# A change to a kernel

A Trainium2 kernel in raw Bass. Each change is traced through the code before it is run; then its result is given, and at the end why.

## The inputs

The reference program's inputs, by name, type and shape:

~~~text
x: float32 [8, 256, 320]
ctx_768: float32 [8, 77, 192]
L0_xattn_Wq: float32 [320, 320]
L0_xattn_Wk: float32 [192, 320]
L0_xattn_Wv: float32 [192, 320]
L0_xattn_Wq_ca: float32 [4, 320]
L0_xattn_Wk_ca: float32 [192, 320]
L0_xattn_Wv_ca: float32 [192, 320]
L0_xattn_Wout: float32 [320, 320]
L0_xattn_b_out: float32 [320]
L1_xattn_Wq: float32 [320, 320]
L1_xattn_Wk: float32 [192, 320]
L1_xattn_Wv: float32 [192, 320]
L1_xattn_Wo: float32 [320, 320]
L1_xattn_bo: float32 [320]
~~~

## The kernel

This version passes the check below. Parts that the changes do not touch are left out, as marked.

~~~python
import concourse.bass as bass
from concourse import mybir
from contextlib import ExitStack
import numpy as np
B, SQ, H = 8, 256, 320
CTX, CAD, T = 77, 192, 4
QT = SQ // 128
CK = CAD // 2
HEADS0, D0, KEYS0 = 8, 40, CTX - T
HEADS1, D1, KEYS1 = 20, 16, CTX
HG0 = [3, 3, 2]
G0 = [h * D0 for h in HG0]
CCOL = HEADS0 * CAD
NC = CCOL // 128
PAIRS = HEADS0 // 2
HT = HEADS0 * T
SCALE0, SCALE1 = float(D0) ** -0.5, float(D1) ** -0.5
CA_ROW = 96
STACK = 9
WQ0C, WOC, WQ1C = H + CA_ROW - G0[2] + HT, 384, 384
KB, XK = 220, HEADS0 * (D0 + 1) + 24
HEADS_OF_TILE = [[0, 2, 4], [1, 3, 5], [6, 7]]
STRIPS1 = [(t, s) for t in range(3) for s in range(4)]
SLOTS, LAST = B + 2, B - 1
KT0 = 3 * WQ0C
def offsets(sizes):
    return [sum(sizes[:i]) for i in range(len(sizes))]
GO0, HO0 = offsets(G0), offsets(HG0)
SMALL = {"ident": 128, "head0": 3, "head8k": 24, "head8v": 24, "head96": HEADS0, "par": 2, "bias1": 3}
def job_order():
    out = []
    def jobs(batch, name, *idx):
        out.extend((name, i, batch) for i in (idx or (0,)))
    for i in range(SLOTS):
        b, c, d, e = i, i - 1, i - 2, i - 3
        s1, s2, s3, s4 = b < B, 0 <= c < B, 0 <= d < B, 0 <= e < B
# ... lines 37 to 42 left out
        if s3:
            jobs(d, "M1")
        if s2 and not s1:
            jobs(c, "S2")
# ... lines 47 to 110 left out
JOB = job_order()
# ... lines 112 to 139 left out
def xattn_kernel(nc, t):
    f32, f32r, bf16 = mybir.dt.float32, mybir.dt.float32r, mybir.dt.bfloat16
    ALU, ACT, AX = mybir.AluOpType, mybir.ActivationFunctionType, mybir.AxisListType.X
    es = ExitStack()
    with es:
        def sb(name, shape, dt=f32):
            return es.enter_context(nc.sbuf_tensor(name, shape, dt))
        def sem(name):
            return es.enter_context(nc.semaphore(name))
        def flat(buf):
            return buf if len(buf.shape) == 2 else buf[:, :, :].rearrange("p a n -> p (a n)")
# ... lines 151 to 168 left out
        ca = sb("ca", [3 * HT, B, CAD], f32r)
        xt = [sb(f"xt{i}", [128, 3, SQ]) for i in range(2)]
        xhi, xlo = sb("xhi", [128, 3, SQ], f32r), sb("xlo", [128, 2, SQ], f32r)
        x1hi, x1lo = xhi, xlo
# ... lines 173 to 197 left out
        def inside(buf, at=0, n=H):
            return buf[0:CK, at:at + 2 * n].rearrange("p (j n) -> p j n", j=2)
        kp1flat = flat(kp1)
        enc = flat(u1)[0:CK, 0:2 * B * CTX].rearrange("p (j b k) -> p j b k", j=2, b=B)
        wk0, wv0, wk1 = inside(v1, 3 * PAIRS * 128), inside(flat(atu1)), inside(flat(q1), 0, WQ1C)
        ca_whole = kp1flat[0:3 * HT, 0:B * CAD]
        wkca, wvca = (inside(kp1flat, B * CAD + 2 * H * i) for i in range(2))
        wv1 = inside(flat(rb1))
        wq0t = v1[0:120, 0:3 * PAIRS * 128].rearrange("p (g n) -> p g n", g=3)
        wq0w = prob[:, 0:3 * WQ0C].rearrange("p (g n) -> p g n", g=3)
        wo0w, wq1w, wo1w = (flat(x1all)[:, a:a + n].rearrange("p (g n) -> p g n", g=3)
                            for a, n in ((0, 3 * WOC), (3 * WOC, 3 * WQ1C), (0, 3 * H)))
        kt0lo = prob[0:120, KT0:KT0 + 3 * B * KEYS0].rearrange("p (b g k) -> p b g k", g=3, b=B)
        sel_whole = flat(uc)[:, 0:6 * KEYS1]
        k2bd, v2bd = u0, atu0
        v2whi = flat(at1hi).rearrange("p (a n) -> p a n", a=2)
        v2wlo = flat(at0lo).rearrange("p (a n) -> p a n", a=2)
        spare = flat(xkeys)
        vz, onez = spare[0:KEYS1, 0:HEADS1 * 32], spare[0:KEYS1, HEADS1 * 32:HEADS1 * 32 + 64]
        whole, rden = u0[:, 0:3, :], flat(uc).rearrange("p (k q) -> p k q", q=SQ)
        lasthi, lastlo = at0hi, at0lo
        bank = [es.enter_context(nc.psum_tensor(f"bank{i}", [128, 512], f32)) for i in range(8)]
        def dram(name, shape):
            return nc.dram_tensor(name, shape, f32, kind="Internal").ap()
        k_d, q_d = dram("k0_scratch", (120, 2, B, 3 * KEYS0)), dram("q0_scratch", (120, 2, 3 * SQ))
        klo_d = dram("k0lo_scratch", (120, B, 3 * KEYS0))
        v_d = dram("v2w_scratch", (B, HT, 2, WOC))
        u0_d, u0b_d, u1_d = dram("u0_scratch", (128, 3 * SQ)), dram("u0b_scratch", (128, SQ)), dram("u1_scratch", (4, 5, D1, SQ))
        r0_d, r1_d, rc_d = dram("rec0_scratch", (2, 4 * SQ)), dram("rec1_scratch", (4, 5 * SQ)), dram("recc_scratch", (2, PAIRS * CAD))
        full = [sem(f"bank{i}_full") for i in range(8)]
        free = [sem(f"bank{i}_drained") for i in range(8)]
        enc_in, wk0_in, wv0_in, wkca_in, wk1_in, wv1_in, wq0t_in = (
            sem(n) for n in ("enc_loaded", "wk0_loaded", "wv0_loaded", "wkca_loaded", "wk1_loaded", "wv1_loaded", "wq0t_loaded"))
        wq0_in, wq1_in, wo0_in, wo1_in = (sem(n) for n in ("wq0_loaded", "wq1_loaded", "wo0_loaded", "wo1_loaded"))
        ca_in, small_in, sel_in, expand_in = (sem(n) for n in ("ca_loaded", "small_loaded", "sel_loaded", "expand_loaded"))
        whi_ready, wlo_ready, sel_ready = sem("weights_high_ready"), sem("weights_low_ready"), sem("sel_ready")
        ca_hi, ca_split = sem("ca_high"), sem("ca_split")
        khi_ready, k2v2_masked = sem("k0_high_ready"), sem("k2_v2_masked")
        v2whi_ready = sem("v2w_high_ready")
        pool_init, dve_init, k_st, v2w_st = sem("pool_buffers_initialised"), sem("dve_buffers_initialised"), sem("k0_stored"), sem("v2w_stored")
        xt_in, xkeys_in, at0u_in, at1u_in = sem("xt_loaded"), sem("xkeys_loaded"), sem("at0_loaded"), sem("at1_loaded")
        k0s_in = [sem(f"k0s{i}_loaded") for i in range(2)]
        xhi_ready, xlo_ready, x1hi_ready, x1lo_ready = (sem(n) for n in ("xhi_ready", "xlo_ready", "x1hi_ready", "x1lo_ready"))
        kbd0_ready, cast_ready = sem("kbd0_ready"), sem("cast_ready")
        g_hi, g_copied, q0hi_ready, q0hi2_ready = sem("g_high"), sem("g_copied"), sem("q0hi_ready"), sem("q0hi2_ready")
        q_st, q0s_in, mtc_in = sem("q0_stored"), sem("q0_stack_loaded"), sem("mtc_placed")
        den0_in, den1_in, denc_in = (sem(n) for n in ("den0_gathered", "den1_gathered", "denc_gathered"))
        rec0_ready, rec1_ready, recc_ready = (sem(n) for n in ("rec0_ready", "rec1_ready", "recc_ready"))
        rec0_st, rec1_st, recc_st = (sem(n) for n in ("rec0_stored", "rec1_stored", "recc_stored"))
        rb0_in, rb1_in, rbc_in = (sem(n) for n in ("rb0_spread", "rb1_spread", "rbc_spread"))
        at0_ready, u0_st, u1_st = (sem(n) for n in ("at0_normalised", "u0_stored", "u1_stored"))
        at0hi_ready, at0lo_ready, at1hi_ready, at1lo_ready = (sem(n) for n in ("at0hi_ready", "at0lo_ready", "at1hi_ready", "at1lo_ready"))
        at1_step = sem("at1_normalised")
        v2w_in, hsc_ready = sem("v2w_loaded"), sem("hsc_ready")
        xlo_step, x1lo_step, at1lo_step, at0lo_zero = (sem(n) for n in ("xlo_step", "x1lo_step", "at1lo_step", "at0lo_zeroed"))
        soft2, e2_ready, p2_ready = sem("soft2_step"), sem("e2_ready"), sem("p2_ready")
        m_rounded, m_split = sem("negm1_rounded"), sem("negm1_split")
        vz_clear, vz_ready = sem("vz_cleared"), sem("vz_ready")
        lasthi_ready, lastlo_ready = sem("last_high_ready"), sem("last_low_ready")
        ex_hi, out_st = sem("expanded_high"), sem("out_stored")
        def is_full(eng, name, i, batch):
            n = JOB[name, i, batch]
            eng.wait_ge(full[n % 8], n // 8 + 1)
        def drained(eng, name, batch, *idx):
            for i in idx:
                n = JOB[name, i, batch]
                eng.wait_ge(free[n % 8], n // 8 + 1)
        def ps_of(name, i, batch):
            return bank[JOB[name, i, batch] % 8]
        def free_of(name, i, batch):
            return free[JOB[name, i, batch] % 8]
        def full_of(name, i, batch):
            return full[JOB[name, i, batch] % 8]
        enc2_in = sem("enc_second_half_loaded")
        ones_ready = sem("ones_ready")
        block = es.enter_context(nc.Block())
        @block.sync
        def _(sp):
            def load_xt(b):
                sp.dma_start(xt[b % 2][:, :, :], t["xt"][b]).then_inc(xt_in, 16)
            def load_xkeys(b):
                sp.dma_start(flat(xkeys), t["xkeys"][b]).then_inc(xkeys_in, 16)
            def load_k0s(b):
                sp.dma_start(k0s[b % 2][0:2 * D0, :, :].bitcast(f32).rearrange("p (h g) k -> p h (g k)", g=3),
                             k_d.rearrange("(h d) v b n -> (d v) b h n", d=D0)[:, b]).then_inc(k0s_in[b % 2], 16)
                sp.dma_start(k0s[b % 2][2 * D0:3 * D0, :, :].bitcast(f32).rearrange("p (h g) k -> p h (g k)", g=3),
                             klo_d.rearrange("(h d) b n -> d b h n", d=D0)[:, b]).then_inc(k0s_in[b % 2], 16)
            def weight(dst, name, done):
                sp.dma_start(dst, t[name].rearrange("(j p) n -> p j n", p=CK)).then_inc(done, 16)
            def load_enc(half):
                n = 4 * CTX
                sp.dma_start(enc[:, :, 4 * half:4 * half + 4, :].rearrange("p j b k -> p j (b k)"),
                             t["enc"].rearrange("(j p) n -> p j n", p=CK)[:, :, n * half:n * half + n]).then_inc((enc_in, enc2_in)[half], 16)
            weight(wk0, "wk0", wk0_in)
            load_enc(0)
            load_enc(1)
            load_xt(0)
            sp.dma_start(wq0w, t["wq0"]).then_inc(wq0_in, 16)
            sp.dma_start(small[:, :], t["small"]).then_inc(small_in, 16)
            sp.dma_start(ca_whole, t["ca"]).then_inc(ca_in, 16)
            weight(wv0, "wv0", wv0_in)
            weight(wkca, "wkca", wkca_in)
            weight(wvca, "wvca", wkca_in)
            sp.dma_start(wo0w, t["wo0"]).then_inc(wo0_in, 16)
            sp.dma_start(wq0t, t["wq0t"]).then_inc(wq0t_in, 16)
            drained(sp, "K0", 0, *range(6))
            for dst, part in ((k_d[:, 0], kt0hi[:, :, :, :].bitcast(f32)), (k_d[:, 1], kt0hi[:, :, :, :].bitcast(f32)), (klo_d, kt0lo)):
                sp.dma_start(dst.rearrange("r b n -> r (b n)"), part.rearrange("p b g k -> p (b g k)")).then_inc(k_st, 16)
            for i in range(SLOTS):
                b, c, d, e = i, i - 1, i - 2, i - 3
                s1, s2, s3, s4 = b < B, 0 <= c < B, 0 <= d < B, 0 <= e < B
                def load_rows1():
                    sp.wait_ge(u1_st, 64 * (d + 1))
                    if d:
                        sp.wait_ge(at1lo_ready, d)
                    rows = u1_d.rearrange("s j d q -> (s j d) q")
                    sp.dma_start(atu1[:, 0:2, :], rows[0:256].rearrange("(a p) q -> p a q", p=128)).then_inc(at1u_in, 16)
                    for odd in range(2):
                        sp.dma_start(atu1[64 * odd:64 * odd + 64, 2, :], rows[256:320]).then_inc(at1u_in, 16)
                def spread_reciprocals1():
                    sp.wait_ge(rec1_st, 16 * (d + 1))
                    if d:
                        sp.wait_ge(at1hi_ready, d)
                    heads = r1_d.rearrange("s (j q) -> (s j) q", q=SQ)
                    for k in range(2):
                        sp.dma_start(rb1[:, k, :], heads[8 * k:8 * k + 8].unsqueeze(1).to_broadcast([8, D1, SQ])).then_inc(rb1_in, 16)
                    for odd in range(2):
                        sp.dma_start(rb1[64 * odd:64 * odd + 64, 2, :], heads[16:20].unsqueeze(1).to_broadcast([4, D1, SQ])).then_inc(rb1_in, 16)
                def store_out(n):
                    drained(sp, *(("OUT", n, 0, 1) if n < LAST else ("OUL", n, 0, 1, 2)))
                    sp.dma_start(t["out"][n], x1[n % 3]).then_inc(out_st, 16)
                def load_v2w(n):
                    sp.dma_start(wo0[96:128, :, 2, :].bitcast(f32), v_d[n]).then_inc(v2w_in, 16)
                def store_channel_reciprocals(n):
                    sp.wait_ge(recc_ready, n + 1)
                    sp.dma_start(rc_d.rearrange("e n -> (e n)").rearrange("(p n) -> p n", p=32), recc[:, :]).then_inc(recc_st, 16)
                def spread_channel_reciprocals(n):
                    sp.wait_ge(recc_st, 16 * (n + 1))
                    for odd in range(2):
                        sp.dma_start(rbc[64 * odd:64 * odd + 48, :, :].rearrange("p a c -> p (a c)"),
                                     rc_d[odd].unsqueeze(0).to_broadcast([48, PAIRS * CAD])).then_inc(rbc_in, 16)
                if s2 and s1:
                    if c == 0:
                        sp.wait_ge(v2w_st, 32)
                    load_v2w(c)
                if s2 and s1:
                    store_channel_reciprocals(c)
                    spread_channel_reciprocals(c)
                if s1:
                    drained(sp, "Q", b, 0, 1)
                    sp.dma_start(q_d.rearrange("r v n -> r (v n)"), q0[:, :, :, :].bitcast(f32).rearrange("p v g q -> p (v g q)")).then_inc(q_st, 16)
                if i == 0:
                    sp.wait_ge(dve_init, 1)
                    sp.wait_ge(k_st, 48)
                    load_k0s(0)
                if s1:
                    sp.wait_ge(q_st, 16 * (b + 1))
                    rows = q_d.rearrange("(h d) v n -> (d v) h n", d=D0)
                    sp.dma_start(q0s[0:2 * D0, :, :].bitcast(f32).rearrange("p (h g) q -> p h (g q)", g=3), rows).then_inc(q0s_in, 16)
                    rows = q_d[:, 0].rearrange("(h d) n -> d h n", d=D0)
                    sp.dma_start(q0s[2 * D0:3 * D0, :, :].bitcast(f32).rearrange("p (h g) q -> p h (g q)", g=3), rows).then_inc(q0s_in, 16)
                if s1:
                    drained(sp, "M0", b, 0)
                    sp.dma_start(q0s[120:121, :, :].bitcast(f32), mt0[:, :].bitcast(f32)).then_inc(q0s_in, 16)
                    sp.dma_start(cast[96:97, :].bitcast(f32), mtc[:, :].bitcast(f32)).then_inc(mtc_in, 16)
                if i == 0:
                    load_xt(1)
                    load_xkeys(0)
                    weight(wv1, "wv1", wv1_in)
                    sp.dma_start(sel_whole, t["sel"]).then_inc(sel_in, 16)
                    weight(wk1, "wk1", wk1_in)
                    sp.dma_start(wq1w, t["wq1"]).then_inc(wq1_in, 16)
                    sp.dma_start(flat(expand), t["expand"]).then_inc(expand_in, 16)
                if s3 and d < LAST:
                    drained(sp, "PV1", d, 0, 1, 2)
                    for s in range(4):
                        sp.dma_start(u1_d[s].rearrange("j d q -> d j q"), u1[32 * s:32 * s + D1, :, :]).then_inc(u1_st, 16)
                if s1 and b:
                    load_xkeys(b)
                if s3 and d < LAST:
                    sp.wait_ge(rec1_ready, d + 1)
                    sp.dma_start(r1_d.rearrange("s n -> (s n)").rearrange("(p n) -> p n", p=64), rec1[:, :]).then_inc(rec1_st, 16)
                    if s1:
                        load_rows1()
                        spread_reciprocals1()
                    else:
                        spread_reciprocals1()
                        load_rows1()
                if s2 and b + 1 < B:
                    drained(sp, "O", c, 0, 1, 2)
                    load_xt(b + 1)
                if i == 0:
                    drained(sp, "V2W", 0, 0, 1)
                    for v, src in enumerate((v2whi.bitcast(f32), v2wlo.bitcast(f32))):
                        sp.dma_start(v_d.rearrange("(a b) r v n -> (b r) a v n", a=2)[:, :, v, :], src).then_inc(v2w_st, 16)
                    sp.wait_ge(whi_ready, 2)
                    sp.wait_ge(wlo_ready, 2)
                    sp.dma_start(wo1w, t["wo1"]).then_inc(wo1_in, 16)
                if s1:
                    drained(sp, "PV0", b, 0, 1)
                    sp.dma_start(u0_d, u0[:, 0:3, :].rearrange("p j q -> p (j q)")).then_inc(u0_st, 16)
                    sp.dma_start(u0b_d, u0[:, 3, :]).then_inc(u0_st, 16)
                    if b == LAST:
                        load_v2w(b)
                if b + 1 < B:
                    load_k0s(b + 1)
                if s4 and b != LAST:
                    store_out(e)
                if s1:
                    sp.wait_ge(rec0_ready, b + 1)
                    sp.dma_start(r0_d.rearrange("e n -> (e n)").rearrange("(p n) -> p n", p=32), rec0[:, :]).then_inc(rec0_st, 16)
                    sp.wait_ge(u0_st, 32 * (b + 1))
                    if b:
                        sp.wait_ge(at0lo_ready, b)
                    rows = u0_d.rearrange("r (j q) -> (r j) q", q=SQ)
                    for odd in range(2):
                        sp.dma_start(atu0[0:120, odd, :], rows[192 * odd:192 * odd + 120]).then_inc(at0u_in, 16)
                    sp.dma_start(atu0[0:80, 2, :], u0b_d.rearrange("(o r) q -> r o q", o=2)[0:D0]).then_inc(at0u_in, 16)
                    if b == LAST:
                        store_channel_reciprocals(b)
                        spread_channel_reciprocals(b)
                    sp.wait_ge(rec0_st, 16 * (b + 1))
                    for odd in range(2):
                        sp.dma_start(rb0[0:120, odd, :], r0_d[odd].rearrange("(j q) -> j q", q=SQ)[0:3].unsqueeze(0).to_broadcast([D0, 3, SQ])).then_inc(rb0_in, 16)
                    sp.dma_start(rb0[0:80, 2, :], r0_d[:, 3 * SQ:4 * SQ].unsqueeze(0).to_broadcast([D0, 2, SQ])).then_inc(rb0_in, 16)
                    if b == LAST:
                        store_out(e)
                if d == LAST:
                    store_out(d)
            sp.wait_ge(out_st, 16 * B)
        @block.tensor
        def _(pe):
            mm, tr = nc.tensor.matmul, nc.tensor.transpose
            opened = [0]
            def use(name, i, batch):
                n = JOB[name, i, batch]
                assert n == opened[0], (name, i, batch)
                opened[0] += 1
                if n >= 8:
                    pe.wait_ge(free[n % 8], n // 8)
                return bank[n % 8]
            def products(out, whi, wlo, hi, lo, cols):
                for k in range(2):
                    mm(out, whi[:, k, cols], hi[:, k, :], start=k == 0, stop=False)
                    mm(out, whi[:, k, cols], lo[:, k, :], start=False, stop=False)
                    mm(out, wlo[:, k, cols], hi[:, k, :], start=False, stop=False)
                mm(out, whi[:, 2, cols], hi[:, 2, :], start=False, stop=False)
                return mm(out, wlo[:, 2, cols], hi[:, 2, :], start=False, stop=True)
            def setup_k0():
                pe.wait_ge(wk0_in, 16)
                for i in range(6):
                    half, g = divmod(i, 3)
                    if g == 0:
                        pe.wait_ge((enc_in, enc2_in)[half], 16)
                    ps = use("K0", i, 0)
                    for j in range(2):
                        last = mm(ps[0:G0[g], 0:4 * KEYS0], wk0[:, j, GO0[g]:GO0[g] + G0[g]],
                                  enc[:, j, 4 * half:4 * half + 4, 0:KEYS0], start=j == 0, stop=j == 1)
                    last.then_inc(full_of("K0", i, 0), 1)
            def setup_k1():
                pe.wait_ge(wk1_in, 16)
                for i in range(6):
                    m, half = divmod(i, 2)
                    ps = use("K1", i, 0)
                    for j in range(2):
                        last = mm(ps[:, 0:4 * KEYS1], wk1[:, j, 128 * m:128 * m + 128], enc[:, j, 4 * half:4 * half + 4, :], start=j == 0, stop=j == 1)
                    last.then_inc(full_of("K1", i, 0), 1)
            def setup_v(name, w, keys, first, last_):
                for b in range(first, last_):
                    ps = use(name, b, 0)
                    for j in range(2):
                        last = mm(ps[0:keys, 0:H], enc[:, j, b, 0:keys], w[:, j, :], start=j == 0, stop=j == 1)
                    last.then_inc(full_of(name, b, 0), 1)
            def setup_ca():
                pe.wait_ge(wkca_in, 32)
                for i, w in enumerate((wkca, wvca)):
                    ps = use("CA", i, 0)
                    for g in range(3):
                        for j in range(2):
                            last = mm(ps[0:G0[g], g * B * T:(g + 1) * B * T], w[:, j, GO0[g]:GO0[g] + G0[g]],
                                      enc[:, j, :, KEYS0:CTX], start=j == 0, stop=j == 1)
                    last.then_inc(full_of("CA", i, 0), 1)
            def setup_ca_products():
                pe.wait_ge(wq0t_in, 16)
                drained(pe, "CA", 0, 0, 1)
                for half in range(2):
                    ps = use("WK2", half, 0)
                    for e in range(2):
                        p = 2 * half + e
                        for g in range(3):
                            last = mm(ps[:, e * B * HT:(e + 1) * B * HT], wq0t[0:G0[g], g, p * 128:(p + 1) * 128],
                                      k2bd[0:G0[g], g, :], start=g == 0, stop=g == 2)
                    last.then_inc(full_of("WK2", half, 0), 1)
                pe.wait_ge(wo0_in, 16)
                for half in range(2):
                    ps = use("V2W", half, 0)
                    for g in range(3):
                        last = mm(ps[:, 0:WOC], v2bd[0:G0[g], g, 128 * half:128 * (half + 1)], wo0w[0:G0[g], g, :],
                                  start=g == 0, stop=g == 2)
                    last.then_inc(full_of("V2W", half, 0), 1)
            for i in range(SLOTS):
                b, c, d, f = i, i - 1, i - 2, i - 3
                s1, s2, s3, s4 = b < B, 0 <= c < B, 0 <= d < B, 0 <= f < B
                def layer1_scores(first, last_):
                    jobs = [(use("SC1", j, d), j) + STRIPS1[j] for j in range(first, last_)]
                    heads = 2 if first < 8 else 1
                    for e in range(heads):
                        for ps, j, t_, s in jobs:
                            r = slice(32 * s, 32 * s + 32)
                            mm(ps[0:KEYS1, e * SQ:(e + 1) * SQ], kp1[r, d, (2 * t_ + e) * KEYS1:(2 * t_ + e + 1) * KEYS1], q1[r, t_, :], start=True, stop=False)
                        for ps, j, t_, s in jobs:
                            last = mm(ps[0:KEYS1, e * SQ:(e + 1) * SQ], sel[32 * s:32 * s + 12, 2 * t_ + e, :], mt1[32 * s:32 * s + 12, :],
                                      start=False, stop=True)
                            if e == heads - 1:
                                last.then_inc(full_of("SC1", j, d), 1)
                def ca_maxima(first, last_):
                    for j in range(first, last_):
                        ps = use("CS", j, b)
                        for e in range(2):
                            k = (2 * j + e) * 128
                            last = mm(ps[:, e * SQ:(e + 1) * SQ], cast[0:96, k:k + 128], gst[0:96, :], start=True, stop=True)
                        last.then_inc(full_of("CS", j, b), 1)
                def output_projection(k, f):
                    pe.wait_ge(at1hi_ready, f + 1)
                    pe.wait_ge(at1lo_ready, f + 1)
                    ps = use("OUT", k, f)
                    if k == 0:
                        for m in range(2):
                            last = products(ps[:, m * SQ:(m + 1) * SQ], wo1hi, wo1lo, at1hi, at1lo, slice(128 * m, 128 * m + 128))
                    else:
                        last = products(ps[0:64, 0:SQ], wo1hi, wo1lo, at1hi, at1lo, slice(256, 320))
                    last.then_inc(full_of("OUT", k, f), 1)
                def channel_products():
                    pe.wait_ge(hsc_ready, c + 1)
                    if c == 0:
                        drained(pe, "WK2", 0, 0, 1)
                    ps = use("S2", 0, c)
                    for half in range(2):
                        for p in range(PAIRS):
                            last = mm(ps[0:96, half * HT:(half + 1) * HT], uc[:, p, half * 96:(half + 1) * 96], wk2[:, p, c * HT:(c + 1) * HT],
                                      start=p == 0, stop=p == PAIRS - 1)
                    last.then_inc(full_of("S2", 0, c), 1)
                def expansion():
                    pe.wait_ge(p2_ready, c + 1)
                    if c == 0:
                        pe.wait_ge(expand_in, 16)
                    ps = use("EX", 0, c)
                    for half in range(2):
                        last = mm(ps[0:HT, 0:SQ], p2[:, half * HEADS0:(half + 1) * HEADS0, :].rearrange("p h t -> p (h t)"),
                                  expand[:, half, :], start=half == 0, stop=half == 1)
                    last.then_inc(full_of("EX", 0, c), 1)
# ... lines 549 to 564 left out
                        cols = slice(128 * m, 128 * m + 128)
                        mm(outs[m], wo0hi[:, 2, cols], at0hi[:, 2, :], start=False, stop=False)
                        mm(outs[m], wo0hi[:, 2, cols], at0lo[:, 2, :], start=False, stop=False)
                        mm(outs[m], wo0lo[:, 2, cols], at0hi[:, 2, :], start=False, stop=True).then_inc(full_of("O", m, c), 1)
                if d == LAST - 1:
                    output_projection(0, f)
                if i == 0:
                    pe.wait_ge(ones_ready, 1)
                    for _ in range(4):
                        mm(bank[7][:, 0:SQ], flat(rbc)[:, 0:128], flat(rbc)[:, 0:SQ], start=True, stop=True)
                    setup_k0()
                    pe.wait_ge(whi_ready, 1)
                    pe.wait_ge(wlo_ready, 1)
                if s1:
                    pe.wait_ge(xhi_ready, b + 1)
                    pe.wait_ge(xlo_ready, b + 1)
                    ps = use("Q", 0, b)
                    for g in range(2):
                        last = products(ps[0:120, g * SQ:(g + 1) * SQ], wq0hi, wq0lo, xhi, xlo, slice(GO0[g], GO0[g] + 120))
                    last.then_inc(full_of("Q", 0, b), 1)
                    ps = use("Q", 1, b)
                    products(ps[:, 0:SQ], wq0hi, wq0lo, xhi, xlo, slice(240, 368)).then_inc(full_of("Q", 1, b), 1)
                if s3:
                    pe.wait_ge(m_split, d + 1)
                    ps = use("M1", 0, d)
                    for q in range(QT):
                        last = tr(ps[:, q * 128:(q + 1) * 128], negm1[:, q, :], ident[:, :])
                    last.then_inc(full_of("M1", 0, d), 1)
                if s2 and not s1:
                    channel_products()
                if i == 0:
                    pe.wait_ge(wv0_in, 16)
                    setup_v("V0", wv0, KEYS0, 0, 3)
                    setup_ca()
                if i == 1:
                    pe.wait_ge(wv1_in, 16)
                    setup_v("V1", wv1, KEYS1, 0, 4)
                if s3:
                    drained(pe, "M1", d, 0)
                    if d == 0:
                        pe.wait_ge(sel_ready, 1)
                    layer1_scores(0, 4)
                    layer1_scores(4, 8)
                def last_values(k):
                    drained(pe, "SC1", d, *range(4 * k, 4 * k + 4))
                    if k == 0:
                        pe.wait_ge(vz_ready, 1)
                    for name in ("DN", "PVD"):
                        ps = use(name, k, d)
                        for h2 in range(2):
                            for s in range(4):
                                h = 8 * k + 2 * (s if k < 2 else s % 2) + h2
                                w = onez[:, 32 * h2:32 * h2 + 32] if name == "DN" else vz[:, 32 * h:32 * h + 32]
                                last = mm(ps[32 * s:32 * s + 32, 0:SQ], w, p1[:, h, :], start=h2 == 0, stop=h2 == 1)
                        last.then_inc(full_of(name, k, d), 1)
                if s1:
                    pe.wait_ge(cast_ready, b + 1)
                    drained(pe, "Q", b, 1)
                    pe.wait_ge(g_copied, b + 1)
                    ca_maxima(0, 6)
                if s4 and s1:
                    output_projection(1, f)
                if d == LAST - 1:
                    expansion()
                    output_projection_0()
                if s3:
                    layer1_scores(8, 12)
                if d == LAST:
                    for k in range(3):
                        last_values(k)
                    for k in range(2):
                        output_projection(k, f)
                if s1:
                    pe.wait_ge(q0hi_ready, b + 1)
                    pe.wait_ge(kbd0_ready, b + 1)
                    for j in range(3):
                        ps = use("SM", j, b)
# ... lines 642 to 649 left out
                def layer1_values(k):
                    drained(pe, "SC1", d, *range((9, 11, 12)[k]))
                    ps = use("PV1", k, d)
                    for a in range(2 if k < 2 else 1):
                        for s in range(4):
                            h = 5 * s + 2 * k + a
                            at = (d * HEADS1 + h) * 17
                            last = mm(ps[32 * s:32 * s + 32, a * SQ:(a + 1) * SQ], v1[0:KEYS1, at:at + 32], p1[:, h, :], start=True, stop=True)
                    last.then_inc(full_of("PV1", k, d), 1)
# ... lines 659 to 726 left out
                def channel_values(j):
                    drained(pe, "CT", b, *(range(4), range(4, 6))[j])
                    ps = use("CU", j, b)
                    for e in range(2):
                        for k in range(QT):
                            for odd in range(2):
                                h = 4 * j + 2 * e + odd
                                last = mm(ps[64 * odd:64 * odd + 64, e * CAD:(e + 1) * CAD], xkeys[:, k, (D0 + 1) * h:(D0 + 1) * h + 64],
                                          pc[:, k, h * CAD:(h + 1) * CAD], start=k == 0, stop=k == QT - 1)
                    last.then_inc(full_of("CU", j, b), 1)
                if b == LAST:
                    pe.wait_ge(xkeys_in, 16 * (b + 1))
                    channel_values(0)
                    channel_values(1)
                if s2:
                    pe.wait_ge(x1lo_ready, c + 1)
                    ps = use("Q1", 0, c)
                    for m in range(2):
                        last = products(ps[:, m * SQ:(m + 1) * SQ], wq1hi, wq1lo, x1hi, x1lo, slice(128 * m, 128 * m + 128))
                    last.then_inc(full_of("Q1", 0, c), 1)
                    ps = use("Q1", 1, c)
                    products(ps[:, 0:SQ], wq1hi, wq1lo, x1hi, x1lo, slice(256, 384)).then_inc(full_of("Q1", 1, c), 1)
                if b < LAST:
                    pe.wait_ge(xkeys_in, 16 * (b + 1))
                    channel_values(0)
                if s2:
                    drained(pe, "Q1", c, 0, 1)
                    if c == 0:
                        drained(pe, "K1", 0, *range(6))
                    for q in range(QT):
                        banks = [use("SM1", 4 * q + s, c) for s in range(4)]
                        for t_, s in STRIPS1:
                            r = slice(32 * s, 32 * s + 32)
                            n = 2 * KEYS1 if t_ < 2 else KEYS1
                            last = mm(banks[s][:, t_ * 154:t_ * 154 + n], q1[r, t_, q * 128:(q + 1) * 128], kp1[r, c, 2 * t_ * KEYS1:2 * t_ * KEYS1 + n], start=True, stop=True)
                            if t_ == 2:
                                last.then_inc(full_of("SM1", 4 * q + s, c), 1)
                if b < LAST:
                    channel_values(1)
                if b == LAST:
                    output_projection(1, d)
        @block.scalar
        def _(act):
            def copy(out, in_):
                return nc.scalar.activation(out, in_, ACT.Copy)
            def split_x(b):
                act.wait_ge(xt_in, 16 * (b + 1))
                copy(flat(xhi), flat(xt[b % 2])).then_inc(xhi_ready, 1)
            def layer1_exp(d):
                for j in range(12):
                    h, n = (2 * j, 2) if j < 8 else (8 + j, 1)
                    is_full(act, "SC1", j, d)
                    nc.scalar.activation(p1[:, h:h + n, :].rearrange("p h q -> p (h q)"), ps_of("SC1", j, d)[0:KEYS1, 0:n * SQ], ACT.Exp, scale=SCALE1)\
                        .then_inc(free_of("SC1", j, d), 1)
            split_x(0)
            act.wait_ge(wq0_in, 16)
            copy(flat(wq0hi), wq0w.rearrange("p g n -> p (g n)")).then_inc(whi_ready, 1)
            act.wait_ge(dve_init, 1)
            for i in range(6):
                half, g = divmod(i, 3)
                is_full(act, "K0", i, 0)
                copy(kt0hi[0:G0[g], 4 * half:4 * half + 4, g, :], ps_of("K0", i, 0)[0:G0[g], 0:4 * KEYS0].rearrange("p (b k) -> p b k", b=4))\
                    .then_inc(khi_ready, 1)
            for i in range(SLOTS):
                b, c, d, f = i, i - 1, i - 2, i - 3
                s1, s2, s3, s4 = b < B, 0 <= c < B, 0 <= d < B, 0 <= f < B
                if s1:
                    is_full(act, "Q", 0, b)
                    copy(q0hi[0:120, 0:2, :].rearrange("p g q -> p (g q)"), ps_of("Q", 0, b)[0:120, :]).then_inc(q0hi_ready, 1)
                    is_full(act, "Q", 1, b)
                    ps = ps_of("Q", 1, b)
                    copy(gst[0:HT, :], ps[CA_ROW:CA_ROW + HT, 0:SQ]).then_inc(g_hi, 1)
                    copy(q0hi[0:G0[2], 2, :], ps[0:G0[2], 0:SQ]).then_inc(q0hi2_ready, 1)
                    act.wait_ge(g_hi, b + 1)
                    copy(gst[2 * HT:3 * HT, :], gst[0:HT, :].bitcast(f32)).then_inc(g_copied, 1)
                if i == 0:
                    act.wait_ge(wo0_in, 16)
                    copy(wo0hi, wo0w).then_inc(whi_ready, 1)
                    for k in range(B):
                        is_full(act, "V0", k, 0)
                        copy(v0[:, 328 * k:328 * k + 328].rearrange("p (h d) -> p h d", d=41)[:, :, 0:D0],
                             ps_of("V0", k, 0)[0:KEYS0, 0:H].rearrange("p (h d) -> p h d", d=D0)).then_inc(free_of("V0", k, 0), 1)
                    for half in range(2):
                        is_full(act, "WK2", half, 0)
                        copy(wk2[:, 2 * half:2 * half + 2, :].rearrange("p a n -> p (a n)"), ps_of("WK2", half, 0)[:, :])\
                            .then_inc(free_of("WK2", half, 0), 1)
                    split_x(1)
                    for half in range(2):
                        is_full(act, "V2W", half, 0)
                        copy(v2whi[:, half, :], ps_of("V2W", half, 0)[:, 0:WOC]).then_inc(v2whi_ready, 1)
                if i == 1:
                    for k in range(B):
                        is_full(act, "V1", k, 0)
                        copy(v1[0:KEYS1, 340 * k:340 * k + 340].rearrange("p (h d) -> p h d", d=17)[:, :, 0:D1],
                             ps_of("V1", k, 0)[0:KEYS1, 0:H].rearrange("p (h d) -> p h d", d=D1)).then_inc(free_of("V1", k, 0), 1)
                def copy_rows():
                    act.wait_ge(at0_ready, c + 1)
                    copy(at0hi[0:120, 0:2, :], atu0[0:120, 0:2, :])
                    copy(at0hi[0:80, 2, :], atu0[0:80, 2, :]).then_inc(at0hi_ready, 1)
                def exp2():
                    drained(act, "S2", c, 0)
                    nc.scalar.activation(e2[:, :, :], sh2[:, :, :], ACT.Exp, scale=SCALE0).then_inc(e2_ready, 1)
# ... lines 829 to 835 left out
                def gather_layer1():
                    drained(act, "PV1", d, 0, 1, 2)
                    act.dma_start(den1[:, :], u1[D1:128:32, :, :]).then_inc(den1_in, 16)
                def copy_values(k):
                    n = 2 if k < 2 else 1
                    is_full(act, "PV1", k, d)
                    copy(u1[:, 2 * k:2 * k + n, :].rearrange("p a q -> p (a q)"), ps_of("PV1", k, d)[:, 0:n * SQ]).then_inc(free_of("PV1", k, d), 1)
                if s3 and d < LAST:
                    if d:
                        act.wait_ge(u1_st, 64 * d)
                        act.wait_ge(den1_in, 16 * d)
                    copy_values(0)
                    if s4:
                        copy_values(1)
                        copy_values(2)
                        gather_layer1()
                if d == LAST:
                    for k in range(3):
                        drained(act, "PVD", d, k)
                        copy(lasthi[:, k, :], whole[:, k, :]).then_inc(lasthi_ready, 1)
                if s2 and s1:
                    exp2()
                if s3 and not s4:
                    copy_values(1)
                    copy_values(2)
                    gather_layer1()
                if s1:
                    if i == 0:
                        act.wait_ge(k_st, 48)
                        act.wait_ge(wlo_ready, 1)
                    for j in range(4):
                        is_full(act, "SC0", j, b)
                        nc.scalar.activation(p0[:, 2 * j:2 * j + 2, :].rearrange("p h q -> p (h q)"), ps_of("SC0", j, b)[0:KEYS0, :], ACT.Exp, scale=SCALE0)\
                            .then_inc(free_of("SC0", j, b), 1)
                if s1:
                    def channel_exp(k):
                        for q in range(QT):
                            j = 2 * k + q
                            is_full(act, "CT", j, b)
                            nc.scalar.activation(pc[:, q, k * 512:(k + 1) * 512], ps_of("CT", j, b)[:, :], ACT.Exp, scale=SCALE0)\
                                .then_inc(free_of("CT", j, b), 1)
                    channel_exp(0)
                    channel_exp(1)
                    if b:
                        act.wait_ge(u0_st, 32 * b)
                        act.wait_ge(den0_in, 16 * b)
                    for k in range(2):
                        is_full(act, "PV0", k, b)
                        copy(u0[:, 2 * k:2 * k + 2, :].rearrange("p a q -> p (a q)"), ps_of("PV0", k, b)[:, :]).then_inc(free_of("PV0", k, b), 1)
                    channel_exp(2)
                    drained(act, "PV0", b, 0, 1)
                    act.dma_start(den0[:, :], u0[D0:128:64, :, :]).then_inc(den0_in, 16)
                def copy_channel():
                    for j in range(2):
                        is_full(act, "CU", j, b)
                        copy(uc[:, 2 * j:2 * j + 2, :].rearrange("p a c -> p (a c)"), ps_of("CU", j, b)[:, 0:2 * CAD]).then_inc(free_of("CU", j, b), 1)
                    drained(act, "CU", b, 0, 1)
                    act.dma_start(denc[:, :], uc[D0:128:64, :, :]).then_inc(denc_in, 16)
                if b == LAST:
                    drained(act, "S2", c, 0)
                    copy_channel()
                if s2:
                    is_full(act, "Q1", 0, c)
                    copy(q1[:, 0:2, :].rearrange("p a q -> p (a q)"), ps_of("Q1", 0, c)[:, :]).then_inc(free_of("Q1", 0, c), 1)
                    is_full(act, "Q1", 1, c)
                    copy(q1[:, 2, :], ps_of("Q1", 1, c)[:, 0:SQ]).then_inc(free_of("Q1", 1, c), 1)
                if i and b + 1 < B:
                    split_x(b + 1)
                if b < LAST:
                    if c >= 0:
                        drained(act, "S2", c, 0)
                    else:
                        act.wait_ge(sel_ready, 1)
                    copy_channel()
                if i == 0:
                    act.wait_ge(wq1_in, 16)
                    copy(flat(wq1hi), wq1w.rearrange("p g n -> p (g n)")).then_inc(whi_ready, 1)
                    act.wait_ge(wo1_in, 16)
                    copy(flat(wo1hi), wo1w.rearrange("p g n -> p (g n)")).then_inc(whi_ready, 1)
        @block.vector
        def _(dve):
            tt, cp = nc.vector.tensor_tensor, nc.vector.tensor_copy
            def reduce_max_neg(out, in_):
                return nc.vector.tensor_reduce(out=out, in_=in_, axis=AX, op=ALU.max, negate=True)
# ... lines 920 to 938 left out
            def mask_ca(i, mask, dst):
                is_full(dve, "CA", i, 0)
                for g in range(3):
                    r = G0[g]
                    last = tt(dst[0:r, g, :].rearrange("p (b h t) -> p b h t", b=B, h=HEADS0),
                              ps_of("CA", i, 0)[0:r, g * B * T:(g + 1) * B * T].rearrange("p (b t) -> p b t", t=T).unsqueeze(2).to_broadcast([r, B, HEADS0, T]),
                              mask[0:r, g, :].unsqueeze(1).unsqueeze(3).to_broadcast([r, B, HEADS0, T]), ALU.mult)
                last.then_inc(free_of("CA", i, 0), 1)
            for i in range(SLOTS):
                b, c, d, f = i, i - 1, i - 2, i - 3
                s1, s2, s3, s4 = b < B, 0 <= c < B, 0 <= d < B, 0 <= f < B
                def ca_maxima(*idx):
                    for j in idx:
                        is_full(dve, "CS", j, b)
                        reduce_max_neg(negmc[:, 2 * j:2 * j + 2], ps_of("CS", j, b)[:, :].rearrange("p (e k) -> p e k", e=2))\
                            .then_inc(free_of("CS", j, b), 1)
                def layer1_maxima(q):
                    for s in range(4):
                        is_full(dve, "SM1", 4 * q + s, c)
                        reduce_max_neg(negm1[:, q, 32 * s:32 * s + 5], ps_of("SM1", 4 * q + s, c)[:, 0:5 * KEYS1].rearrange("p (h k) -> p h k", k=KEYS1))\
                            .then_inc(free_of("SM1", 4 * q + s, c), 1)
                def layer1_out(k, f):
                    drained(dve, "O", f, 0, 1, 2)
                    is_full(dve, "OUT", k, f)
                    for m in (0, 1) if k == 0 else (2,):
                        r = 128 if m < 2 else 64
                        last = nc.vector.scalar_tensor_tensor(out=x1[f % 3][0:r, m, :], in0=ps_of("OUT", k, f)[0:r, (m % 2) * SQ:(m % 2 + 1) * SQ],
                                                              scalar=bias1[0:r, m:m + 1], in1=x1[f % 3][0:r, m, :], op0=ALU.add, op1=ALU.add)
                    last.then_inc(free_of("OUT", k, f), 1)
                def layer0_rows():
                    dve.wait_ge(at0u_in, 48 * (c + 1))
                    dve.wait_ge(rb0_in, 48 * (c + 1))
                    tt(atu0[0:120, 0:2, :], atu0[0:120, 0:2, :], rb0[0:120, 0:2, :], ALU.mult)
                    tt(atu0[0:80, 2, :], atu0[0:80, 2, :], rb0[0:80, 2, :], ALU.mult).then_inc(at0_ready, 1)
                def channel_reciprocals(n):
                    dve.wait_ge(denc_in, 16 * (n + 1))
                    nc.vector.reciprocal(recc[:, :], denc[:, :]).then_inc(recc_ready, 1)
                def layer1_reciprocals():
                    dve.wait_ge(den1_in, 16 * (d + 1))
                    nc.vector.reciprocal(rec1[:, :], den1[:, :]).then_inc(rec1_ready, 1)
                def layer1_rows(n):
                    dve.wait_ge(at1u_in, 48 * (n + 1))
                    dve.wait_ge(rb1_in, 64 * (n + 1))
                    tt(flat(atu1), flat(atu1), flat(rb1), ALU.mult).then_inc(at1_step, 1)
                    dve.wait_ge(at1_step, n + 1)
                    cp(flat(at1hi), flat(atu1)).then_inc(at1hi_ready, 1)
                def layer0_reciprocals():
                    dve.wait_ge(den0_in, 16 * (b + 1))
                    nc.vector.reciprocal(rec0[:, :], den0[:, :]).then_inc(rec0_ready, 1)
                def copy_negated_maxima():
                    is_full(dve, "M1", 0, d)
                    cp(mt1[:, :], ps_of("M1", 0, d)[:, 0:SQ]).then_inc(free_of("M1", 0, d), 1)
                if s2 and s1:
                    channel_reciprocals(c)
# ... lines 993 to 1077 left out
                if s2:
                    if c >= 3:
                        dve.wait_ge(out_st, 16 * (c - 2))
                    for m in range(3):
                        is_full(dve, "O", m, c)
                        tt(x1[c % 3][:, m, :], ps_of("O", m, c)[:, 0:SQ], xt[c % 2][:, m, :], ALU.add).then_inc(free_of("O", m, c), 1)
                    drained(dve, "O", c, 0, 1, 2)
                    cp(flat(x1hi), flat(x1[c % 3])).then_inc(x1hi_ready, 1)
# ... lines 1086 to 1120 left out
        def _(pool):
# ... lines 1122 to 1124 left out
            def split_x(b):
                pool.wait_ge(xhi_ready, b + 1)
                tt(flat(xlo), flat(xt[b % 2])[:, 0:2 * SQ], flat(xhi)[:, 0:2 * SQ].bitcast(f32), ALU.subtract).then_inc(xlo_step, 1)
                pool.wait_ge(xlo_step, b + 1)
                tt(xhi[64:128, 2, :], xt[b % 2][64:128, 2, :], xhi[64:128, 2, :].bitcast(f32), ALU.subtract).then_inc(xlo_ready, 1)
                pool.wait_ge(xlo_ready, b + 1)
            def build_cast(b):
                tt(cast[0:96, :].rearrange("p (h c) -> p h c", c=CAD), ca[:, b, :].bitcast(f32).unsqueeze(1).to_broadcast([96, HEADS0, CAD]),
                   head96[0:96, :].unsqueeze(2).to_broadcast([96, HEADS0, CAD]), ALU.mult).then_inc(cast_ready, 1)
            def build_kbd0(b):
                for g in range(3):
                    r, h = G0[g], HG0[g]
                    last = tt(kbd0[0:r, KB * g:KB * g + h * KEYS0].rearrange("p (h k) -> p h k", k=KEYS0),
                              kt0hi[0:r, b, g, :].bitcast(f32).unsqueeze(1).to_broadcast([r, h, KEYS0]),
                              head0[0:r, 0:h].unsqueeze(2).to_broadcast([r, h, KEYS0]), ALU.mult)
                last.then_inc(kbd0_ready, 1)
            def split_weight(hi, lo, whole, loaded, n):
                pool.wait_ge(loaded, 16)
                pool.wait_ge(whi_ready, n)
                tt(lo, whole, hi.bitcast(f32), ALU.subtract).then_inc(wlo_ready, 1)
# ... lines 1145 to 1216 left out
_OUT = (B, 128, 3, SQ)
def kernel(**inputs):
# ... lines 1219 to 1222 left out
    def tiles(w, sizes, double):
        out = np.zeros((128, len(sizes), w.shape[1]), np.float32)
        for g, o in enumerate(offsets(sizes)):
            out[0:sizes[g], g] = w[o:o + sizes[g]]
        if double:
            out[64:128, 2] = out[0:64, 2]
        return out
# ... lines 1230 to 1245 left out
    c["bias1"] = tiles(a["L1_xattn_bo"].reshape(H, 1), [128, 128, 64], False).reshape(128, 3)
    xt = x.transpose(0, 2, 1).reshape(B, H, SQ)
    xkeys = np.zeros((B, 128, QT, XK), np.float32)
    xheads = xkeys[..., 0:HEADS0 * (D0 + 1)].reshape(B, 128, QT, HEADS0, D0 + 1)
# ... lines 1250 to 1252 left out
    arrays = {
        "xt": np.stack([tiles(xt[b], [128, 128, 64], True) for b in range(B)]), "xkeys": xkeys.reshape(B, 128, -1),
        "enc": ctx.transpose(2, 0, 1).reshape(CAD, B * CTX),
        "ca": np.broadcast_to(ctx[:, KEYS0:, :].transpose(1, 0, 2), (3, HEADS0, T, B, CAD)).reshape(3 * HT, B * CAD),
# ... lines 1257 to 1266 left out
    for name, v in arrays.items():
        feed["in_" + name] = np.ascontiguousarray(v, dtype=np.float32)
        t[name] = nc.dram_tensor("in_" + name, v.shape, f32, kind="ExternalInput").ap()
    t["out"] = nc.dram_tensor("out_t", _OUT, f32, kind="ExternalOutput").ap()
# ... lines 1271 to 1275 left out
~~~

## The check

Each version is built for the chip and then run in the instruction-level simulator with its race detector on. The run must end, and the outputs must be finite and agree with the reference within bounds. A version can fail by a data race, a semaphore race, a deadlock, NaN or inf, wrong values, a read of memory that it has not written, or a refusal by the build. The simulator fills memory that was never written with NaN and refuses most reads of bytes that still belong to an earlier tile.

## Change 1, to the kernel above

~~~diff
--- before.py
+++ after.py
@@ -300,6 +300,7 @@
             weight(wvca, "wvca", wkca_in)
             sp.dma_start(wo0w, t["wo0"]).then_inc(wo0_in, 16)
             sp.dma_start(wq0t, t["wq0t"]).then_inc(wq0t_in, 16)
+            load_xt(1)
             drained(sp, "K0", 0, *range(6))
             for dst, part in ((k_d[:, 0], kt0hi[:, :, :, :].bitcast(f32)), (k_d[:, 1], kt0hi[:, :, :, :].bitcast(f32)), (klo_d, kt0lo)):
                 sp.dma_start(dst.rearrange("r b n -> r (b n)"), part.rearrange("p b g k -> p (b g k)")).then_inc(k_st, 16)
@@ -361,7 +362,6 @@
                     sp.dma_start(q0s[120:121, :, :].bitcast(f32), mt0[:, :].bitcast(f32)).then_inc(q0s_in, 16)
                     sp.dma_start(cast[96:97, :].bitcast(f32), mtc[:, :].bitcast(f32)).then_inc(mtc_in, 16)
                 if i == 0:
-                    load_xt(1)
                     load_xkeys(0)
                     weight(wv1, "wv1", wv1_in)
                     sp.dma_start(sel_whole, t["sel"]).then_inc(sel_in, 16)
@@ -383,9 +383,6 @@
                     else:
                         spread_reciprocals1()
                         load_rows1()
-                if s2 and b + 1 < B:
-                    drained(sp, "O", c, 0, 1, 2)
-                    load_xt(b + 1)
                 if i == 0:
                     drained(sp, "V2W", 0, 0, 1)
                     for v, src in enumerate((v2whi.bitcast(f32), v2wlo.bitcast(f32))):
@@ -505,6 +502,8 @@
                         for ps, j, t_, s in jobs:
                             r = slice(32 * s, 32 * s + 32)
                             mm(ps[0:KEYS1, e * SQ:(e + 1) * SQ], kp1[r, d, (2 * t_ + e) * KEYS1:(2 * t_ + e + 1) * KEYS1], q1[r, t_, :], start=True, stop=False)
+                        if first == e == 0:
+                            drained(pe, "M1", d, 0)
                         for ps, j, t_, s in jobs:
                             last = mm(ps[0:KEYS1, e * SQ:(e + 1) * SQ], sel[32 * s:32 * s + 12, 2 * t_ + e, :], mt1[32 * s:32 * s + 12, :],
                                       start=False, stop=True)
@@ -600,7 +599,6 @@
                     pe.wait_ge(wv1_in, 16)
                     setup_v("V1", wv1, KEYS1, 0, 4)
                 if s3:
-                    drained(pe, "M1", d, 0)
                     if d == 0:
                         pe.wait_ge(sel_ready, 1)
                     layer1_scores(0, 4)
@@ -778,6 +776,8 @@
                     is_full(act, "SC1", j, d)
                     nc.scalar.activation(p1[:, h:h + n, :].rearrange("p h q -> p (h q)"), ps_of("SC1", j, d)[0:KEYS1, 0:n * SQ], ACT.Exp, scale=SCALE1)\
                         .then_inc(free_of("SC1", j, d), 1)
+            def load_xt(b):
+                act.dma_start(xt[b % 2][:, :, :], t["xt"][b]).then_inc(xt_in, 16)
             split_x(0)
             act.wait_ge(wq0_in, 16)
             copy(flat(wq0hi), wq0w.rearrange("p g n -> p (g n)")).then_inc(whi_ready, 1)
@@ -874,6 +874,9 @@
                             is_full(act, "CT", j, b)
                             nc.scalar.activation(pc[:, q, k * 512:(k + 1) * 512], ps_of("CT", j, b)[:, :], ACT.Exp, scale=SCALE0)\
                                 .then_inc(free_of("CT", j, b), 1)
+                    if i and b + 1 < B:
+                        drained(act, "O", c, 0, 1, 2)
+                        load_xt(b + 1)
                     channel_exp(0)
                     channel_exp(1)
                     if b:
~~~

### Trace

1. The hunks, in order.
   - SP setup: `load_xt(1)` is added after the `wq0t` load and before `drained(sp, "K0", ...)`. It touches xt[1] and xt_in.
   - SP slot 0: the old `load_xt(1)` after the M0 stores is removed.
   - SP steady state: `drained(sp, "O", c, 0, 1, 2)` and `load_xt(b + 1)` are removed.
   - PE `layer1_scores`: `drained(pe, "M1", d, 0)` is now inside, under `first == e == 0`, between the q1 products and the mt1 products. The outer wait is removed.
   - ACT: a local `load_xt` is defined that issues the same transfer from ACT. For i >= 1 and b + 1 < B it runs after `drained(act, "O", c, 0, 1, 2)`, between the SC0 exponentials and `channel_exp(0)`.

2. Shapes and engines. `act.dma_start(xt[b % 2][:, :, :], t["xt"][b])` moves f32 [128, 3, 256] from DRAM to SBUF with no cast. ACT already issues DMAs (`den0`, `denc`), so the form is legal. No buffer is added.

3. The M1 move. The first matmul group reads kp1 and q1 and writes SC1 banks 0 to 3, each opened by `use`, which waits for the bank's previous drain. Does it need mt1? Only the second group reads `mt1[32 * s:32 * s + 12, :]`. In the call (0, 4), first is 0, so at e = 0 the wait stands before that group. At e = 1, and in the calls (4, 8) and (8, 12), the PE has already passed it. `sel_ready` is awaited before the call when d is 0. q1 for batch d was drained by `drained(pe, "Q1", c, 0, 1)` one slot earlier, when c had that value, and K1 was drained there in the first such slot. For d = 0, 3 and 7 the reads are covered. Could the M1 drain now depend on these matmuls? The DVE copy needs `is_full(dve, "M1", 0, d)`, whose transposes were issued before SC1. The DVE lines around the call to `copy_negated_maxima` are left out, and no cycle shows in the printed ones.

4. The steady-state xt reload, first trip: i = 1, b = 1, c = 0. ACT loads xt(2) into xt[0]. The readers of xt(0) are ACT's copy to xhi, the pool's subtractions and the DVE's `tt(x1[c % 3][:, m, :], ps_of("O", m, c)..., xt[c % 2]...)`. The last increments the drain counts, so the wait on all three O jobs covers the DVE. O(0) comes after Q(0) on PE, and Q(0) waited for `xlo_ready`, which the pool increments after its last xt read. Those reads are ordered. Middle trip i = 4: xt(5) goes to xt[1], last read for batch 3, covered the same way by O(3). Last trip i = 6: xt(7) goes to xt[1] after O(5). At i = 7, b + 1 = 8, so there is no load.

5. Counts on xt_in in the steady state. ACT's own `split_x(b)` waited for 16 * (b + 1) before `load_xt(b + 1)` is issued: `split_x(1)` runs in slot 0 and `split_x(2)` at the end of slot 1, before slot 2. Each of those loads is thus issued after the previous target has been met, and the later wait `split_x(b + 1)` needs 16 * (b + 2). The total is 8 loads, 128, and `split_x(7)` waits for 128. Nothing is missing or double.

6. Can the new ACT wait form a cycle? ACT now stops before `channel_exp(0)` until the DVE drains O(c). If the DVE did work needing den0 of batch b or CT results before its O block, it would wait on a later ACT instruction. PE would likewise have to issue O(c) before anything that needs a CT drain. DVE lines 993 to 1077 and the PE lines holding most of the O projection are left out, so this cycle can be neither closed nor shown. It could first matter in slot 1.

7. The early `load_xt(1)`. Its target xt[1] has no earlier user, so the data itself is safe. What about the semaphore? The SP sequence is `load_xt(0)`, then wq0, small, ca, wv0, wkca, wvca, wo0, wq0t, then `load_xt(1)`. Every one is a `dma_start` and none is preceded by a wait; the first SP wait is `drained(sp, "K0", 0, *range(6))`, after it. Both xt transfers increment the one xt_in, by 16 each, and can be in flight together.

8. The waiting side. ACT begins with `split_x(0)`, whose wait is `act.wait_ge(xt_in, 16 * (0 + 1))`, so 16. It stands for xt(0). With both loads outstanding, the 16 can be composed of, say, 12 engine completions of xt(0) and 4 of xt(1). The Trainium skill, in "DMA: Bandwidth & Descriptors", states exactly this: two DMAs in flight sharing a semaphore let the wait for the earlier one pass before it has fully landed, and completion is not FIFO per issuing engine. Eight transfers issued in between give distance in time but no ordering.

9. Is there an indirect edge from the wait to the issue of `load_xt(1)`? In the version before, SP passed `drained(sp, "M0", b, 0)` first. The preceding `drained(sp, "Q", b, 0, 1)` depended on Q(0), hence on `xhi_ready`, hence on `split_x(0)` having passed its wait. That chain ordered every increment of xt(1) after the wait at 16. In the new position even the K0 drain comes later, so no edge is left. The later wait of 32 in `split_x(1)` counts both loads and is sound.

10. Comparison with other shared semaphores at start. `wkca_in` gets 32 from two loads, but its only printed wait is 32. `k_st` gets 48 and is awaited at 48. The enc halves use `enc_in` and `enc2_in`, and the k0s loads use one semaphore per parity. Only xt_in now has an intermediate threshold with two unordered contributors.

11. Weighing. The wait at 16 can be met by different increments on every build of this program, in the first instructions of ACT, before any slot-1 cycle could arise. A read of xt[0] before it has landed would follow from the same missing order, but the semaphore is what breaks first. The hang of step 6 remains possible but rests on unseen lines and comes later. The forecast is a semaphore race on xt_in between `load_xt(0)`, `load_xt(1)` and the wait in `split_x(0)`.

Verdict before the run: it fails with a semaphore race (chance of passing: 7 in 100).

### Result

The version failed with a semaphore race.

~~~text
SemaphoreRace: Activation (I-3807) waits for semaphore $143 xt_loaded >= 16, which can be met by SP (I-55) (incremented it to 16) and also by SP (I-64) (incremented it to 32): on hardware the wait may pass after either.
~~~

## Trying a fix

Steps 7 to 9 found it: Activation I-3807 is the wait of `split_x(0)`, SP I-55 is `load_xt(0)`, and SP I-64, eight transfers later, is the moved `load_xt(1)`. The repair can order its increment after that wait; a wait for the first `xhi_ready` does.

~~~diff
--- before.py
+++ after.py
@@ -301,4 +301,5 @@
             sp.dma_start(wo0w, t["wo0"]).then_inc(wo0_in, 16)
             sp.dma_start(wq0t, t["wq0t"]).then_inc(wq0t_in, 16)
+            sp.wait_ge(xhi_ready, 1)
             load_xt(1)
             drained(sp, "K0", 0, *range(6))
~~~

The first `xhi_ready` comes from the copy behind the wait at 16, so `load_xt(1)` now follows that wait. The copy needs only `load_xt(0)`, already issued, and the second `xhi_ready` needs xt(1), so the new wait adds neither a cycle nor a second race. The main risk is the unproved ACT wait on O before `channel_exp(0)`, whose producers stand partly on left-out lines; a pass remains more likely. Chance of passing: 80 in 100.

The patched version passed the check.

The run confirms the cure in the simulator; the patched version was not run on a chip. The early `load_xt(1)` stays, but more order is added than its separate buffer needs: it is not issued until xt(0) has landed and been copied, so the two loads no longer overlap. "I-64, eight transfers later" is loose: eight transfers lie between, and I-64 is the ninth. The risk named for O rested on left-out lines. The moved M1 drain and the ACT reload passed only together.

## Why change 1 failed

A wait for at least a count is safe against an increment it did not count if that increment is ordered after the wait, or after the increments that the wait counted. The rule comes from the simulator's check; the skill page named in step 8 describes the same hazard for two DMAs in flight on one semaphore. Before the change, the Q(0) drain, through `xhi_ready`, supplied the first order. A chip could therefore copy stale parts of `xt[0]` into `xhi` (not run).

The trace in hindsight. The forecast was right. Steps 7 to 9 decided it, and they hold. Step 6 left a possible hang open because DVE and PE lines are left out. The patched version keeps the same `drained(act, "O", c, 0, 1, 2)` and passed, so no such hang occurs in the simulator. It keeps the moved M1 drain too, so the cycle asked about in step 3 does not occur there either. The "Only xt_in" in step 10 rests on printed waits; several waits, such as those on `k0s_in`, are left out.

To carry over. When a prefetch DMA is moved earlier on its queue, check whether it shares a semaphore with a load whose lower threshold is still awaited, and whether the waits it skipped were what ordered its increment after that wait, or after the increments that the wait counts.
